# Final layer norm in the combine block: apply step moved from the vector engine to the scalar engine, with a per-row offset and reworked signals

A Trainium2 kernel in raw Bass, reviewed for correctness before it was run.

## The reference

~~~python
import numpy as np
import jax
import jax.numpy as jnp
def _softmax(x, axis=-1):
    return jax.nn.softmax(x, axis=axis)
def _gelu(x):
    return jax.nn.gelu(x, approximate=True)
def _silu(x):
    return jax.nn.silu(x)
def _sigmoid(x):
    return jax.nn.sigmoid(x)
def _layernorm(x, axis=-1, eps=1e-05):
    m = jnp.mean(x, axis=axis, keepdims=True)
    v = jnp.var(x, axis=axis, keepdims=True)
    return (x - m) / jnp.sqrt(v + eps)
def _scatter_add(tgt, idx, src, axis=0):
    return tgt.at[idx].add(src)
def _segment_sum(src, seg, n):
    return jax.ops.segment_sum(src, seg, n)
kernel_name = 'mk_seq_postln_d2_jaxref_r8_59ee39'
def setup_inputs(seed: int=0):
    np.random.seed(seed)
    _w = jnp.asarray
    def _L0_attn_setup():
        import jax, jax.numpy as jnp
        import numpy as np
        D_MODEL = 256
        D_STATE = 64
        EXPAND = 2
        N_HEADS = 64
        NGROUPS = 1
        CHUNK = 32
        D_INNER = EXPAND * D_MODEL
        HEAD_DIM = D_INNER // N_HEADS
        BC = NGROUPS * D_STATE
        D_PROJ = 2 * D_INNER + 2 * BC + 2 * N_HEADS + D_STATE // 2
        SCALE = D_STATE ** (-0.5)
        EPS = 1e-06
        BATCH, T = (2, 256)
        def _rms_norm(x):
            return x * jax.lax.rsqrt(jnp.mean(x * x, axis=-1, keepdims=True) + EPS)
        def _rope_pairs(x, cos, sin):
            h = x.shape[-1] // 2
            x1, x2 = (x[..., :h], x[..., h:])
            return jnp.concatenate([x1 * cos - x2 * sin, x1 * sin + x2 * cos], axis=-1)
        def _segsum(v):
            L = v.shape[-1]
            cs = jnp.cumsum(v, axis=-1)
            d = cs[..., :, None] - cs[..., None, :]
            mask = jnp.tril(jnp.ones((L, L), dtype=bool))
            return jnp.where(mask, d, -jnp.inf)
        def _ssd_chunked(x, A, Bm, Cm, dt):
            b, Tt, H, P = x.shape
            rep = H // NGROUPS
            Bh = jnp.repeat(Bm, rep, axis=2)
            Ch = jnp.repeat(Cm, rep, axis=2) * SCALE
            c = Tt // CHUNK
            xd = (x * dt[..., None]).reshape(b, c, CHUNK, H, P)
            Bh = Bh.reshape(b, c, CHUNK, H, D_STATE)
            Ch = Ch.reshape(b, c, CHUNK, H, D_STATE)
            dA = (dt * A).reshape(b, c, CHUNK, H)
            Acs = jnp.cumsum(dA, axis=2)
            Lm = jnp.exp(_segsum(jnp.moveaxis(dA, 3, 2)))
            Y_diag = jnp.einsum('bclhn,bcshn,bchls,bcshp->bclhp', Ch, Bh, Lm, xd)
            decay_states = jnp.exp(Acs[:, :, -1:, :] - Acs)
            states = jnp.einsum('bclhn,bclh,bclhp->bchpn', Bh, decay_states, xd)
            chunk_decay = jnp.exp(Acs[:, :, -1])
            def step(h, inp):
                dec, s = inp
                return (h * dec[:, :, None, None] + s, h)
            h0 = jnp.zeros((b, H, P, D_STATE), x.dtype)
            _, prev = jax.lax.scan(step, h0, (jnp.moveaxis(chunk_decay, 1, 0), jnp.moveaxis(states, 1, 0)))
            prev = jnp.moveaxis(prev, 0, 1)
            Y_off = jnp.einsum('bclhn,bchpn,bclh->bclhp', Ch, prev, jnp.exp(Acs))
            return (Y_diag + Y_off).reshape(b, Tt, H, P)
        key = jax.random.key(seed)
        k = jax.random.split(key, 4)
        x = jax.random.normal(k[0], (BATCH, T, D_MODEL), dtype=jnp.float32)
        W_in = jax.random.normal(k[1], (D_MODEL, D_PROJ), dtype=jnp.float32) * D_MODEL ** (-0.5)
        W_out = jax.random.normal(k[2], (D_INNER, D_MODEL), dtype=jnp.float32) * D_INNER ** (-0.5)
        A_log = jnp.zeros((N_HEADS,), jnp.float32)
        dt_bias = jnp.zeros((N_HEADS,), jnp.float32)
        B_norm_bias = jnp.ones((NGROUPS, D_STATE), jnp.float32)
        C_norm_bias = jnp.ones((NGROUPS, D_STATE), jnp.float32)
        return {'x': x, 'W_in': W_in, 'A_log': A_log, 'dt_bias': dt_bias, 'B_norm_bias': B_norm_bias, 'C_norm_bias': C_norm_bias, 'W_out': W_out}
    _L0_attn_in = _L0_attn_setup()
    def _L0_ffn_setup():
        import jax, jax.numpy as jnp
        import numpy as np
        DIM = 256
        HID = 704
        ZERO_POINT = 128.0
        def _qlinear(x, wq, scale):
            W = (wq.astype(jnp.float32) - ZERO_POINT) * scale[:, None]
            return jnp.einsum('bsd,hd->bsh', x, W)
        key = jax.random.key(seed)
        ks = jax.random.split(key, 7)
        B, S = (4, 256)
        sg = jax.random.uniform(ks[1], (HID,)) * (0.02 / np.sqrt(DIM)) + 0.0001
        su = jax.random.uniform(ks[3], (HID,)) * (0.02 / np.sqrt(DIM)) + 0.0001
        sd = jax.random.uniform(ks[5], (DIM,)) * (0.02 / np.sqrt(HID)) + 0.0001
        return {'x': jax.random.normal(ks[0], (B, S, DIM), dtype=jnp.float32), 'wq_gate': jax.random.randint(ks[2], (HID, DIM), 0, 32, dtype=jnp.int32), 's_gate': sg, 'wq_up': jax.random.randint(ks[4], (HID, DIM), 0, 32, dtype=jnp.int32), 's_up': su, 'wq_down': jax.random.randint(ks[6], (DIM, HID), 0, 32, dtype=jnp.int32), 's_down': sd}
    _L0_ffn_in = _L0_ffn_setup()
    def _L1_attn_setup():
        import jax, jax.numpy as jnp
        import numpy as np
        EPS = 1.1920929e-07
        def _rms(x):
            return x * jax.lax.rsqrt(jnp.mean(x * x, axis=-1, keepdims=True) + EPS)
        key = jax.random.key(seed)
        k0, k1, k2, k3 = jax.random.split(key, 4)
        B, S, D, DFF = (4, 256, 256, 1024)
        x = jax.random.normal(k0, (B, S, D), dtype=jnp.float32)
        w_qkv = jax.random.normal(k1, (3 * D, D), dtype=jnp.float32) * 0.02
        w_swiglu = jax.random.normal(k2, (2 * DFF, D), dtype=jnp.float32) * 0.02
        w_out = jax.random.normal(k3, (D, DFF), dtype=jnp.float32) * 0.02
        return {'x': x, 'w_qkv': w_qkv, 'w_swiglu': w_swiglu, 'w_out': w_out}
    _L1_attn_in = _L1_attn_setup()
    def _L1_ffn_setup():
        import jax, jax.numpy as jnp
        import numpy as np
        E, K = (16, 4)
        C, H = (256, 448)
        B, T = (2, 64)
        STD = 0.02
        key = jax.random.key(seed)
        ks = jax.random.split(key, 5)
        x = jax.random.normal(ks[0], (B, T, C), jnp.float32)
        W_up = jax.random.normal(ks[1], (E, H, C), jnp.float32) * STD
        W_gate = jax.random.normal(ks[2], (E, H, C), jnp.float32) * STD
        W_down = jax.random.normal(ks[3], (E, C, H), jnp.float32) * STD
        gate_inp = jax.random.normal(ks[4], (E, C), jnp.float32) * STD
        return {'x': x, 'W_up': W_up, 'W_gate': W_gate, 'W_down': W_down, 'gate_inp': gate_inp}
    _L1_ffn_in = _L1_ffn_setup()
    _d = {'L0_attn_x': _L0_attn_in['x'], 'L0_attn_W_in': _L0_attn_in['W_in'], 'L0_attn_A_log': _L0_attn_in['A_log'], 'L0_attn_dt_bias': _L0_attn_in['dt_bias'], 'L0_attn_B_norm_bias': _L0_attn_in['B_norm_bias'], 'L0_attn_C_norm_bias': _L0_attn_in['C_norm_bias'], 'L0_attn_W_out': _L0_attn_in['W_out'], 'L0_ffn_wq_gate': _L0_ffn_in['wq_gate'], 'L0_ffn_s_gate': _L0_ffn_in['s_gate'], 'L0_ffn_wq_up': _L0_ffn_in['wq_up'], 'L0_ffn_s_up': _L0_ffn_in['s_up'], 'L0_ffn_wq_down': _L0_ffn_in['wq_down'], 'L0_ffn_s_down': _L0_ffn_in['s_down'], 'L1_attn_w_qkv': _L1_attn_in['w_qkv'], 'L1_attn_w_swiglu': _L1_attn_in['w_swiglu'], 'L1_attn_w_out': _L1_attn_in['w_out'], 'L1_ffn_W_up': _L1_ffn_in['W_up'], 'L1_ffn_W_gate': _L1_ffn_in['W_gate'], 'L1_ffn_W_down': _L1_ffn_in['W_down'], 'L1_ffn_gate_inp': _L1_ffn_in['gate_inp']}
    _x0 = _d['L0_attn_x']
    _d['L0_attn_x'] = jax.random.normal(jax.random.fold_in(jax.random.key(seed), 1), (16, 256, 256), dtype=_x0.dtype)
    del _x0
    return _d
def reference(L0_attn_x, L0_attn_W_in, L0_attn_A_log, L0_attn_dt_bias, L0_attn_B_norm_bias, L0_attn_C_norm_bias, L0_attn_W_out, L0_ffn_wq_gate, L0_ffn_s_gate, L0_ffn_wq_up, L0_ffn_s_up, L0_ffn_wq_down, L0_ffn_s_down, L1_attn_w_qkv, L1_attn_w_swiglu, L1_attn_w_out, L1_ffn_W_up, L1_ffn_W_gate, L1_ffn_W_down, L1_ffn_gate_inp):
    def _L0_attn_ref(x, W_in, A_log, dt_bias, B_norm_bias, C_norm_bias, W_out):
        import jax, jax.numpy as jnp
        import numpy as np
        D_MODEL = 256
        D_STATE = 64
        EXPAND = 2
        N_HEADS = 64
        NGROUPS = 1
        CHUNK = 32
        D_INNER = EXPAND * D_MODEL
        HEAD_DIM = D_INNER // N_HEADS
        BC = NGROUPS * D_STATE
        D_PROJ = 2 * D_INNER + 2 * BC + 2 * N_HEADS + D_STATE // 2
        SCALE = D_STATE ** (-0.5)
        EPS = 1e-06
        BATCH, T = (2, 256)
        def _rms_norm(x):
            return x * jax.lax.rsqrt(jnp.mean(x * x, axis=-1, keepdims=True) + EPS)
        def _rope_pairs(x, cos, sin):
            h = x.shape[-1] // 2
            x1, x2 = (x[..., :h], x[..., h:])
            return jnp.concatenate([x1 * cos - x2 * sin, x1 * sin + x2 * cos], axis=-1)
        def _segsum(v):
            L = v.shape[-1]
            cs = jnp.cumsum(v, axis=-1)
            d = cs[..., :, None] - cs[..., None, :]
            mask = jnp.tril(jnp.ones((L, L), dtype=bool))
            return jnp.where(mask, d, -jnp.inf)
        def _ssd_chunked(x, A, Bm, Cm, dt):
            b, Tt, H, P = x.shape
            rep = H // NGROUPS
            Bh = jnp.repeat(Bm, rep, axis=2)
            Ch = jnp.repeat(Cm, rep, axis=2) * SCALE
            c = Tt // CHUNK
            xd = (x * dt[..., None]).reshape(b, c, CHUNK, H, P)
            Bh = Bh.reshape(b, c, CHUNK, H, D_STATE)
            Ch = Ch.reshape(b, c, CHUNK, H, D_STATE)
            dA = (dt * A).reshape(b, c, CHUNK, H)
            Acs = jnp.cumsum(dA, axis=2)
            Lm = jnp.exp(_segsum(jnp.moveaxis(dA, 3, 2)))
            Y_diag = jnp.einsum('bclhn,bcshn,bchls,bcshp->bclhp', Ch, Bh, Lm, xd)
            decay_states = jnp.exp(Acs[:, :, -1:, :] - Acs)
            states = jnp.einsum('bclhn,bclh,bclhp->bchpn', Bh, decay_states, xd)
            chunk_decay = jnp.exp(Acs[:, :, -1])
            def step(h, inp):
                dec, s = inp
                return (h * dec[:, :, None, None] + s, h)
            h0 = jnp.zeros((b, H, P, D_STATE), x.dtype)
            _, prev = jax.lax.scan(step, h0, (jnp.moveaxis(chunk_decay, 1, 0), jnp.moveaxis(states, 1, 0)))
            prev = jnp.moveaxis(prev, 0, 1)
            Y_off = jnp.einsum('bclhn,bchpn,bclh->bclhp', Ch, prev, jnp.exp(Acs))
            return (Y_diag + Y_off).reshape(b, Tt, H, P)
        b, Tt, _ = x.shape
        proj = x @ W_in
        d, bc, nh = (D_INNER, BC, N_HEADS)
        z = proj[..., :d]
        x_raw = proj[..., d:2 * d]
        B_mat = proj[..., 2 * d:2 * d + bc].reshape(b, Tt, NGROUPS, D_STATE)
        C_mat = proj[..., 2 * d + bc:2 * d + 2 * bc].reshape(b, Tt, NGROUPS, D_STATE)
        dt_raw = proj[..., 2 * d + 2 * bc:2 * d + 2 * bc + nh]
        lambda_raw = proj[..., 2 * d + 2 * bc + nh:2 * d + 2 * bc + 2 * nh]
        theta_raw = proj[..., 2 * d + 2 * bc + 2 * nh:]
        x_raw = jax.nn.silu(x_raw)
        B_mat = _rms_norm(B_mat) * B_norm_bias
        C_mat = _rms_norm(C_mat) * C_norm_bias
        A = -jnp.exp(A_log)
        dt = jnp.clip(jax.nn.softplus(dt_raw + dt_bias), 0.0001, 0.5)
        dt_mean = jnp.mean(dt, axis=-1, keepdims=True)
        cum = -jnp.cumsum(dt_mean * theta_raw, axis=1)
        cos = jnp.cos(cum)[:, :, None, :]
        sin = jnp.sin(cum)[:, :, None, :]
        B_mat = _rope_pairs(B_mat, cos, sin)
        C_mat = _rope_pairs(C_mat, cos, sin)
        xh = x_raw.reshape(b, Tt, N_HEADS, HEAD_DIM)
        lam = jax.nn.sigmoid(lambda_raw)
        alpha = jnp.exp(A * dt)
        x_gamma = xh * lam[..., None]
        x_shift = jnp.pad(xh[:, :-1], ((0, 0), (1, 0), (0, 0), (0, 0)))
        x_beta = x_shift * ((1.0 - lam) * alpha)[..., None]
        B_shift = jnp.pad(B_mat[:, :-1], ((0, 0), (1, 0), (0, 0), (0, 0)))
        y = _ssd_chunked(x_gamma, A, B_mat, C_mat, dt) + _ssd_chunked(x_beta, A, B_shift, C_mat, dt)
        y = y.reshape(b, Tt, D_INNER)
        y = _rms_norm(y) * jax.nn.silu(z)
        return y @ W_out
    def _L0_ffn_ref(x, wq_gate, s_gate, wq_up, s_up, wq_down, s_down):
        import jax, jax.numpy as jnp
        import numpy as np
        DIM = 256
        HID = 704
        ZERO_POINT = 128.0
        def _qlinear(x, wq, scale):
            W = (wq.astype(jnp.float32) - ZERO_POINT) * scale[:, None]
            return jnp.einsum('bsd,hd->bsh', x, W)
        gate = _qlinear(x, wq_gate, s_gate)
        gate = jax.nn.silu(gate)
        up = _qlinear(x, wq_up, s_up)
        return _qlinear(gate * up, wq_down, s_down)
    def _L1_attn_ref(x, w_qkv, w_swiglu, w_out):
        import jax, jax.numpy as jnp
        import numpy as np
        EPS = 1.1920929e-07
        def _rms(x):
            return x * jax.lax.rsqrt(jnp.mean(x * x, axis=-1, keepdims=True) + EPS)
        qkv = _rms(x) @ w_qkv.T
        q, k, v = jnp.split(qkv, 3, axis=-1)
        q = _rms(q)
        k = _rms(k)
        w = jnp.exp(k)
        kv_cum = jnp.cumsum(w * v, axis=1)
        w_cum = jnp.cumsum(w, axis=1)
        y = jax.nn.sigmoid(q) * (kv_cum / (w_cum + 1e-06))
        uv = y @ w_swiglu.T
        u, g = jnp.split(uv, 2, axis=-1)
        return x + u * jax.nn.silu(g) @ w_out.T
    def _L1_ffn_ref(x, W_up, W_gate, W_down, gate_inp):
        import jax, jax.numpy as jnp
        import numpy as np
        E, K = (16, 4)
        C, H = (256, 448)
        B, T = (2, 64)
        STD = 0.02
        b, t, c = x.shape
        xf = x.reshape(b * t, c)
        logits = xf @ gate_inp.T
        topv, topi = jax.lax.top_k(logits, K)
        w = jax.nn.softmax(topv.astype(jnp.float32), axis=-1).astype(x.dtype)
        n = xf.shape[0]
        dense_w = jnp.zeros((n, E), x.dtype).at[jnp.arange(n)[:, None], topi].set(w)
        u = jnp.einsum('nc,ehc->neh', xf, W_up)
        g = jnp.einsum('nc,ehc->neh', xf, W_gate)
        h = jax.nn.silu(g) * u
        y = jnp.einsum('neh,ech,ne->nc', h, W_down, dense_w)
        return y.reshape(b, t, c)
    x = L0_attn_x
    x = _layernorm(x + _L0_attn_ref(x, L0_attn_W_in, L0_attn_A_log, L0_attn_dt_bias, L0_attn_B_norm_bias, L0_attn_C_norm_bias, L0_attn_W_out), axis=-1)
    x = _layernorm(x + _L0_ffn_ref(x, L0_ffn_wq_gate, L0_ffn_s_gate, L0_ffn_wq_up, L0_ffn_s_up, L0_ffn_wq_down, L0_ffn_s_down), axis=-1)
    x = _layernorm(x + _L1_attn_ref(x, L1_attn_w_qkv, L1_attn_w_swiglu, L1_attn_w_out), axis=-1)
    x = _layernorm(x + _L1_ffn_ref(x, L1_ffn_W_up, L1_ffn_W_gate, L1_ffn_W_down, L1_ffn_gate_inp), axis=-1)
    return x
_drawn_inputs = setup_inputs
def setup_inputs(seed=0):
    import zlib
    import numpy as np
    out = dict(_drawn_inputs(seed))
    spreads = {'L0_attn_A_log': (0.0, 0.1),
     'L0_attn_dt_bias': (0.0, 0.638),
     'L0_attn_B_norm_bias': (1.0, 0.2),
     'L0_attn_C_norm_bias': (1.0, 0.2)}
    factors = {'L0_ffn_s_gate': 8.0,
     'L0_ffn_s_up': 8.0,
     'L0_ffn_s_down': 8.0,
     'L1_attn_w_qkv': 8.0,
     'L1_attn_w_swiglu': 8.0,
     'L1_attn_w_out': 8.0,
     'L1_ffn_W_up': 4.958,
     'L1_ffn_W_gate': 5.001,
     'L1_ffn_W_down': 4.922,
     'L1_ffn_gate_inp': 5.655}
    for name, (base, spread) in spreads.items():
        noise = np.random.default_rng([zlib.crc32(name.encode()), seed]).standard_normal(out[name].shape)
        drawn = base * np.exp(spread * noise) if base else spread * noise
        out[name] = jnp.asarray(drawn.astype(out[name].dtype))
    for name, factor in factors.items():
        out[name] = (out[name] * factor).astype(out[name].dtype)
    return out
~~~

## The kernel before

This version passed the check below.

Parts that the change does not touch are left out, as marked.

~~~python
from contextlib import ExitStack
import numpy as np
import concourse.bass as bass
from concourse import mybir
F32 = mybir.dt.float32
BF16 = mybir.dt.bfloat16
I32 = mybir.dt.int32
U32 = mybir.dt.uint32
ALU = mybir.AluOpType
ACT = mybir.ActivationFunctionType
AX_X = mybir.AxisListType.X
P = 128
T = 256
NT = T // P
D = 256
DC = D // P
DI = 512
H = 64
HD = DI // H
N = 64
REST = 2 * N + 2 * H + N // 2
LV = 7
FH = 704
FJ = (FH + P - 1) // P
SH = 1024
SJ = SH // P
NE = 16
TOPK = 4
EH = 448
EC = 112
EJ = EH // EC
WP = 6
UN = 8
US = 4
MAGIC = 1.5 * 2.0 ** 23
LN_EPS = 1e-5
RMS_EPS = 1.1920929e-07
TWO_PI_HI = 6.28125
TWO_PI_LO = 2.0 * np.pi - 6.28125
DT_MIN, DT_MAX = 0.0001, 0.5
DVE_A, DVE_B = 20, 16
SUFFIX, PREFIX, STRICT, ONES, SHIFT, EDGE, IDENT = range(LV, LV + 7)
# ... lines 43 to 63 left out
class Signal:
# ... lines 65 to 68 left out
    def before(self, s):
        return s * self.per
def later(s, n=1):
    return not isinstance(s, int) or s >= n
class Carrier:
# ... lines 74 to 95 left out
ORDER = (["F1", "D8", "F2", "B1T", "F4.0", "C7", "B1.0", "C7L", "B1.1", "WH.0", "F4.1", "B1.2", "F4.2", "B1.3", "WL.0", "B1.4"]
# ... lines 97 to 100 left out
SHIFT_OF = {"N": 1, "W": 0, "F": 0, "A": 0, "B": -1, "C": -2, "D": -3}
def run_skewed(eng, nseq, pieces):
    def one_round(i):
        for name in ORDER:
            s = i + SHIFT_OF[name[0]]
            whole, _, k = name.partition(".")
            if whole in pieces and (not isinstance(i, int) or 0 <= s < nseq):
                pieces[whole](s, *([int(k)] if k else []))
    first, end = 3, max(3, nseq - 1)
    for i in range(-1, first):
        one_round(i)
    if end > first:
        with eng.Fori(first, end) as i:
            one_round(i)
    for i in range(end, nseq + 3):
        one_round(i)
def weight_piece(k):
# ... lines 118 to 121 left out
def build(nc, ins, out):
    nseq = ins["x"].shape[0] // T
    ntok = nseq * T
    cap = ntok + P
    ntile = tile_count(ntok)
    nslot = (NE + 1) * cap
    meta_dram = nc.dram_tensor("meta_dram", [nslot, 4], U32).ap()
    x3_dram = nc.dram_tensor("x3_dram", [ntok, D], F32).ap()
    sums_dram = [nc.dram_tensor(f"sums_dram{n}", [ntok + P, D], F32).ap() for n in range(2)]
    split_ug = nc.dram_tensor("split_ug", [NE, P, 2, DC, 2 * EH], BF16).ap()
    split_dn = nc.dram_tensor("split_dn", [NE, EC, 2, EJ, D], BF16).ap()
    assert nseq == NE
    with ExitStack() as whole:
        ident = whole.enter_context(nc.sbuf_tensor("ident", [P, P], F32))
        waited = whole.enter_context(nc.semaphore("waited"))
        small = whole.enter_context(nc.sbuf_tensor("small", [P, ins["small"].shape[1]], F32))
        base = whole.enter_context(nc.sbuf_tensor("base", [P, NE], F32))
        layers_block(nc, ins, nseq, cap, ident, waited, small, base, meta_dram, x3_dram, sums_dram, split_ug, split_dn)
        experts_block(nc, ntok, cap, ntile, ident, waited, small, base, meta_dram, x3_dram, sums_dram, split_ug, split_dn)
        combine_block(nc, nseq, waited, sums_dram, out)
SM_P, SM_E, SM_TRI, SM_I = 0, 1, 1 + NE, 1 + NE + NE * NE
def small_constants(ntile):
# ... lines 144 to 154 left out
def layers_block(nc, ins, nseq, cap, ident, waited, small, base, meta_dram, x3_dram, sums_dram, split_ug, split_dn):
    with ExitStack() as ctx:
        def sb(name, shape, dt=F32):
            return ctx.enter_context(nc.sbuf_tensor(name, shape, dt))
        def sig(name, per):
            return Signal(ctx.enter_context(nc.semaphore(name)), per)
# ... lines 161 to 253 left out
        pa = ctx.enter_context(nc.psum_tensor("pa", [P, 4, 512], F32))
        pb = ctx.enter_context(nc.psum_tensor("pb", [P, 4, 512], F32))
# ... lines 256 to 370 left out
        def _(sp):
# ... lines 372 to 374 left out
            def load_x(s):
                if later(s):
                    sp.wait_ge(z_projected.sem, z_projected.before(s))
                sp.dma_start(xT[:, :, :], ins["xT"].rearrange("(c p) t -> p c t", p=P)[:, :, bass.ds(s * T, T)]
                             ).then_inc(xT_in.sem, 16)
            def load_rows(s):
                if later(s):
                    sp.wait_ge(x1_ready.sem, x1_ready.before(s))
                sp.dma_start(x_row[:, :, :], ins["x"][bass.ds(s * T, T), :].rearrange("(t p) d -> p t d", p=P)
                             ).then_inc(x_row_in.sem, 16)
                if isinstance(s, int) and s == 0:
# ... lines 386 to 391 left out
                    for sums in sums_dram:
                        sp.dma_start(sums[nseq * T:nseq * T + P, :], nothing[:, 0:D]).then_inc(sums_cleared.sem, 16)
                    sp.wait_ge(padding_in.sem, padding_in.at(0))
                    for e in range(NE + 1):
# ... lines 396 to 413 left out
            def store_piece(e, k):
# ... lines 415 to 425 left out
                elif not isinstance(e, int) or e + 1 < NE:
                    load_piece(e + 1, k + 2 - WP)
            run_skewed(sp, nseq, {"N0": load_x, "F1": load_rows, "C7": store_x3, "WL": store_piece})
            for n in range(2):
                sp.wait_ge(piece_stored[n].sem, piece_stored[n].at(NE - 1))
            sp.wait_ge(sums_cleared.sem, sums_cleared.at(0))
            sp.wait_ge(x3_stored.sem, x3_stored.at(nseq - 1))
        @block.tensor
        def _(pe):
# ... lines 435 to 442 left out
            def f1(s):
                if isinstance(s, int) and s == 0:
                    pe.wait_ge(setup_loaded.sem, setup_loaded.at(0))
                pe.wait_ge(xT_in.sem, xT_in.at(s))
                if later(s):
                    pe.wait_ge(ynT_ready.sem, ynT_ready.before(s))
                project(s, 2 * DI, REST, 0, rest_projected)
            def f2(s):
                if later(s):
                    pe.wait_ge(norm1[0].sem, norm1[0].before(s))
                project(s, DI, DI, 2, x_projected)
# ... lines 454 to 541 left out
            def b2(s):
                if later(s):
                    pe.wait_ge(meta_ready.sem, meta_ready.before(s))
                pe.wait_ge(ffn_h.sem, ffn_h.at(s, FJ - 1))
# ... lines 546 to 605 left out
            def c8(s):
# ... lines 607 to 612 left out
                mm(pb[:, 3, 2 * NE:3 * NE], ones, chosen[:, 1, :], start=False, stop=True
                   ).then_inc(counted.sem, 1)
            run_skewed(pe, nseq, {"F1": f1, "F2": f2, "F3": f3, "A2": a2, "A2L": a2_late, "A3": a3, "A3L": a3_late,
                                  "A4": a4, "A5": a5, "A6": a6, "B1T": b1_first, "B1": b1, "B2": b2, "B3T": b3_first,
                                  "B3": b3, "B4": b4, "B5T": b5_first, "B5": b5, "B6": b6, "C7": c7, "C7L": c7_late, "C8": c8})
        @block.scalar
        def _(act):
# ... lines 620 to 673 left out
            def b1(s, j):
# ... lines 675 to 678 left out
                act_f(sg[0:rows, j % 2, :], pb[0:rows, 1 + j % 2, 0:T], ACT.Silu,
                      scale=s_gu[0:rows, 0, j:j + 1]).then_inc(ffn_silu.sem, 1)
            def b3_first(s):
                transposed(x2_transposed, x2T_ready, s)
            def b3(s):
# ... lines 684 to 690 left out
                for t in range(NT):
                    act_f(wv[:, t, 0, :], pb[:, 1 + t, D:2 * D], ACT.Exp, scale=qk_ss[:, t, 1:2]
                          ).then_inc(k_exp.sem, 1)
                for t in range(NT):
                    act_f(eq[:, t, :], pb[:, 1 + t, 0:D], ACT.Exp, scale=qk_ss[:, t, 0:1]).then_inc(q_exp.sem, 1)
            def b5_first(s):
                transposed(yc_transposed, ycT_ready, s)
# ... lines 698 to 711 left out
            def high(e, k):
                rows, width = weight_piece(k)[:2]
                act.wait_ge(piece_in[k % 2].sem, piece_in[k % 2].at(e, 16 * (k // 2 + 1)))
                if k >= 2:
                    act.wait_ge(piece_stored[k % 2].sem, piece_stored[k % 2].at(e, 16 * (k // 2)))
                elif later(e):
                    act.wait_ge(piece_stored[k % 2].sem, piece_stored[k % 2].before(e))
                act_f(w_parts[0:rows, k % 2, 0, 0:width], w_stage[0:rows, k % 2, 0:width], ACT.Copy
                      ).then_inc(piece_high.sem, 1)
            run_skewed(act, nseq, {"WH": high, "F1": f1, "F2": f2, "F3": f3, "F4": f4, "A2": a2, "A2L": a2_late, "A3": a3,
                                   "A3L": a3_late, "A5": a5, "B1T": b1_first, "B1": b1, "B3T": b3_first, "B3": b3, "B5T": b5_first,
                                   "B5": b5, "C7": c7, "C7L": c7_late, "C8": c8})
        @block.gpsimd
        def _(pool):
# ... lines 726 to 733 left out
            def root_mean(chain, ap, n, eps):
                carrier.take()
                chain.step(nc.gpsimd.tensor_scalar(ap, ap, 1.0 / n, eps, ALU.mult, ALU.add))
                return nc.gpsimd.tensor_tensor(ap, ap, exponent(ap), ALU.pow)
            def deviation(chain, norm, mv, s):
                pool.wait_ge(norm[0].sem, norm[0].at(s))
                carrier.take()
                chain.step(nc.gpsimd.tensor_scalar(mv[:, :, 1:2], mv[:, :, 1:2], 1e-5, None, ALU.add))
                nc.gpsimd.tensor_tensor(mv[:, :, 1:2], mv[:, :, 1:2], power[:, 0:NT].unsqueeze(2), ALU.pow
                                        ).then_inc(norm[1].sem, 1)
            def f1(s):
                pa_.start(s)
# ... lines 746 to 797 left out
            def d8(s):
# ... lines 799 to 802 left out
                for t in range(NT):
                    for j in range(TOPK):
                        nc.gpsimd.indirect_dma_start(
                            out=meta_dram, out_offset=bass.IndirectOffsetOnAxis(ap=slot[:, t, j:j + 1], axis=0),
                            in_=meta[:, t, j, :], in_offset=None).then_inc(meta_stored.sem, 16)
            run_skewed(pool, nseq, {"F1": f1, "A2": a2, "A3L": a3_late, "A3M": a3_rest, "A4": a4, "A5": a5, "A6": a6, "B2": b2,
                                    "B3": b3, "B6": b6, "D8": d8})
            pool.wait_ge(meta_stored.sem, meta_stored.at(nseq - 1))
        @block.vector
        def _(dve):
# ... lines 813 to 842 left out
            def f4(s, k):
# ... lines 844 to 862 left out
                ca.step(vec.tensor_reduce(dtm[:, :], dt[:, :, :], AX_X, ALU.add))
                vec.tensor_tensor(q[:, :, :], dt[:, :, :], ld[:, :, :], ALU.subtract)
                for t in range(NT):
                    last = vec.tensor_scalar(dth[:, t, :], rest[:, t, REST - N // 2:REST], dtm[:, t:t + 1], 1.0 / H,
                                             ALU.mult, ALU.mult)
                last.then_inc(steps_ready.sem, 1)
            def a2(s):
# ... lines 870 to 874 left out
                ca.step(vec.tensor_scalar(turns[:, :, :, :], ang[:, :, :, :], float(0.5 / np.pi), MAGIC,
                                          ALU.mult, ALU.add))
                ca.step(vec.tensor_scalar(turns[:, :, :, :], turns[:, :, :, :], MAGIC, None, ALU.subtract))
                flat = "p t c n -> p (t c n)"
                an, tu = ang[:, :, :, :].rearrange(flat), turns[:, :, :, :].rearrange(flat)
# ... lines 880 to 891 left out
                vec.tensor_tensor(bcr[:, :, :, 0:half], bct[:, :, :, 0:half], bcu[:, :, :, half:N], ALU.add)
                vec.tensor_tensor(bcr[:, :, :, half:N], bct[:, :, :, half:N], bcu[:, :, :, 0:half], ALU.subtract
                                  ).then_inc(roped.sem, 1)
                dve.wait_ge(roped.sem, roped.at(s))
# ... lines 896 to 922 left out
            def a6(s):
# ... lines 924 to 926 left out
                ca.step(vec.tensor_tensor(r1[:, :, :], x_row[:, :, :], pa[:, 2, :].rearrange("p (t d) -> p t d", t=NT),
                                          ALU.add))
                if later(s):
                    dve.wait_ge(x2_ready.sem, x2_ready.before(s))
                layer_norm(ca, s, r1, st1, mv1, norm1, x1, x1_ready)
                ca.end()
                if isinstance(s, int) and s == 0:
# ... lines 934 to 945 left out
                    vec.tensor_tensor(w_down[0:r, FJ - 1, :], w_down[0:r, FJ - 1, :], s_down[0:r, :],
                                      ALU.mult).then_inc(dequantised.sem, 1)
            def statistics(chain, src, stats, mv, norm):
                for t in range(NT):
                    last = vec.bn_stats(stats[:, t, :], src[:, t, :])
                chain.step(last)
                carrier.take()
                for t in range(NT):
                    last = vec.bn_aggr(mv[:, t, :], stats[:, t, :])
                last.then_inc(norm[0].sem, 1)
            def layer_norm(chain, s, src, stats, mv, norm, to, done):
                statistics(chain, src, stats, mv, norm)
                dve.wait_ge(norm[1].sem, norm[1].at(s))
                for t in range(NT):
                    vec.tensor_scalar(to[:, t, :], src[:, t, :], mv[:, t, 0:1], mv[:, t, 1:2], ALU.subtract, ALU.mult
                                      ).then_inc(done.sem, 1)
            def b1(s, j):
# ... lines 963 to 973 left out
            def b2_late(s):
                dve.wait_ge(norm2[1].sem, norm2[1].at(s))
                for o, to, done in ((NT, x2n, x2n_ready), (0, x2, x2_ready)):
                    for t in range(NT):
                        vec.tensor_scalar(to[:, t, :], r2[:, t, :], mv2[:, t, 0:1], scales[:, o + t:o + t + 1],
                                          ALU.subtract, ALU.mult).then_inc(done.sem, 1)
            def b3(s):
                dve.wait_ge(v_projected.sem, v_projected.at(s))
# ... lines 982 to 1001 left out
            def b6(s, t):
# ... lines 1003 to 1005 left out
                cb_.step(vec.scalar_tensor_tensor(r2[:, :, :], x2[:, :, :], 2.0,
                                                  pb[:, 3, :].rearrange("p (t d) -> p t d", t=NT), ALU.mult, ALU.add))
                if later(s):
                    dve.wait_ge(x3_stored.sem, x3_stored.before(s))
                layer_norm(cb_, s, r2, st2, mv2, norm3, x3, x3_ready)
            def c7_late(s):
# ... lines 1012 to 1020 left out
                vec.tensor_tensor(ez[:, :, :], top[:, :, 0:TOPK], top[:, :, 0:1].broadcast_to([P, NT, TOPK]),
                                  ALU.subtract).then_inc(gap_ready.sem, 1)
                dve.wait_ge(gap_ready.sem, gap_ready.at(s))
                cb_.step(vec.tensor_copy(topf[:, :, :], topi[:, :, 0:TOPK]))
# ... lines 1025 to 1031 left out
            def c8(s):
# ... lines 1033 to 1035 left out
                cb_.step(vec.reciprocal(esum[:, :], esum[:, :]))
                if later(s):
                    dve.wait_ge(meta_stored.sem, meta_stored.before(s))
                vec.tensor_tensor(meta[:, :, :, 2].bitcast(F32), ez[:, :, :], spread(esum[:, :], 2, TOPK), ALU.mult)
# ... lines 1040 to 1055 left out
            def low(e, k):
                rows, width = weight_piece(k)[:2]
                dve.wait_ge(piece_high.sem, piece_high.at(e, k + 1))
                vec.tensor_tensor(w_parts[0:rows, k % 2, 1, 0:width], w_stage[0:rows, k % 2, 0:width],
                                  w_parts[0:rows, k % 2, 0, 0:width], ALU.subtract).then_inc(piece_low.sem, 1)
            run_skewed(dve, nseq, {"WL": low, "F1": f1, "F2": f2, "F4": f4, "A2": a2, "A2L": a2_late, "AU": decayed, "A4": a4, "A5": a5,
                                   "A6": a6, "B1": b1, "B2": b2, "B2L": b2_late, "B3": b3, "B4": b4, "B5": b5,
                                   "B6": b6, "C7L": c7_late, "C8": c8})
def heads(ap):
    return ap.rearrange("p t (h d) -> p t h d", d=HD)
def experts_block(nc, ntok, cap, ntile, ident, waited, small, base, meta_dram, x3_dram, sums_dram, split_ug, split_dn):
    XS = UN // 2
    with ExitStack() as ctx:
        def sb(name, shape, dt=F32):
            return ctx.enter_context(nc.sbuf_tensor(name, shape, dt))
        def sig(name, per):
            return Signal(ctx.enter_context(nc.semaphore(name)), per)
# ... lines 1073 to 1090 left out
        pu = ctx.enter_context(nc.psum_tensor("pu", [P, 4, 512], F32))
        ph = ctx.enter_context(nc.psum_tensor("ph", [P, 2, 512], F32))
        px = ctx.enter_context(nc.psum_tensor("px", [P, 512], F32))
        py = ctx.enter_context(nc.psum_tensor("py", [P, 512], F32))
# ... lines 1095 to 1131 left out
        def _(sp):
            carrier = Carrier(sp, waited)
            def load_meta(r, m):
                i = UN * r + m
                if later(i, UN):
                    sp.wait_ge(y_stored[m % 2].sem, y_stored[m % 2].at(UN // 2 * (r - 1) + m // 2))
                carrier.take()
# ... lines 1139 to 1147 left out
        def _(pe):
            mm = nc.tensor.matmul
            def transpose_x(r, m):
                i = UN * r + m
                pe.wait_ge(x_in[m % XS].sem, x_in[m % XS].at(2 * r + m // XS))
                if later(i):
                    pe.wait_ge(x_split.sem, x_split.before(i))
                for c in range(DC):
                    last = nc.tensor.transpose(px[:, c * P:(c + 1) * P], xin[:, m % XS, c * P:(c + 1) * P], ident)
                last.then_inc(x_transposed.sem, 1)
            def up_gate(r, m):
# ... lines 1159 to 1162 left out
                if isinstance(i, int) and i < NE:
                    pe.wait_ge(weights_in[group_of[i]].sem, weights_in[group_of[i]].at(0))
                if later(i, 2):
                    pe.wait_ge(hid_ready.sem, hid_ready.at(i - 2))
                for w in range(2):
# ... lines 1168 to 1175 left out
            def transpose_h(r, m):
                i = UN * r + m
                b = m % 2
                pe.wait_ge(hid_ready.sem, hid_ready.at(i))
                if later(i, 2):
                    pe.wait_ge(h_split.sem, h_split.at(i - 2))
                for j in range(EJ):
                    last = nc.tensor.transpose(ph[0:EC, b, j * P:(j + 1) * P], hid[:, b, j * EC:(j + 1) * EC], ident)
                last.then_inc(h_transposed.sem, 1)
            def down(r, m):
                i = UN * r + m
                b = m % 2
                e = pe.value_load(table[0:1, 0, bass.ds(i, 1)], min_val=0, max_val=NE - 1)
                pe.wait_ge(h_split.sem, h_split.at(i))
                if later(i):
                    pe.wait_ge(y_ready.sem, y_ready.before(i))
                n = 0
                for j in range(EJ):
                    for hp, wp in ((0, 0), (0, 1), (1, 0)):
                        last = mm(py[:, 0:D], hh[:, b, hp, j, :], w_dn[:, bass.ds(e, 1), wp, j, :],
                                  start=n == 0, stop=n == 3 * EJ - 1)
                        n += 1
                last.then_inc(down_done.sem, 1)
            pe.wait_ge(table_ready.sem, table_ready.at(0))
            def step(r, m):
                parts(r, m, 0, run=up_gate)
                parts(r, m, -1, run=transpose_h)
                parts(r, m, 2, run=transpose_x)
                parts(r, m, -2, run=down)
            steps(pe, step, -2, ntile + 2)
        @block.scalar
        def _(act):
            act_f = nc.scalar.activation
            def x_part(r, m):
                i = UN * r + m
                act.wait_ge(x_transposed.sem, x_transposed.at(i))
                if later(i, 2):
                    act.wait_ge(ug_done.sem, ug_done.at(i - 2))
                act_f(xh[:, m % 2, 0, :, :].rearrange("p c l -> p (c l)"), px[:, 0:D], ACT.Copy
                      ).then_inc(x_high.sem, 1)
            for e in range(NE):
                act.dma_start(w_ug[:, e, :, :, :].rearrange("p h c n -> p (h c n)"),
                              split_ug[e].rearrange("p h c n -> p (h c n)")).then_inc(weights_in[group_of[e]].sem, 16)
                act.dma_start(w_dn[:, e, :, :, :].rearrange("p h j d -> p (h j d)"),
                              split_dn[e].rearrange("p h j d -> p (h j d)")).then_inc(weights_in[group_of[e]].sem, 16)
            def gate_part(r, m):
                i = UN * r + m
                act.wait_ge(ug_done.sem, ug_done.at(i))
                if later(i):
                    act.wait_ge(hid_ready.sem, hid_ready.before(i))
                act_f(gate, pu[:, 2 * (m % 2) + 1, 0:EH], ACT.Silu).then_inc(gate_ready.sem, 1)
            def h_part(r, m):
                i = UN * r + m
                act.wait_ge(h_transposed.sem, h_transposed.at(i))
                if later(i, 2):
                    act.wait_ge(down_done.sem, down_done.at(i - 2))
                act_f(hh[:, m % 2, 0, :, :].rearrange("p j l -> p (j l)"), ph[0:EC, m % 2, :], ACT.Copy
                      ).then_inc(h_high.sem, 1)
            def step(r, m):
                parts(r, m, 0, run=gate_part)
                parts(r, m, -1, run=h_part)
                parts(r, m, 2, run=x_part)
            steps(act, step, -2, ntile + 2)
        @block.vector
        def _(dve):
            vec = nc.vector
            chain = Chain(dve, list_step.sem, list_step.per)
            chain.step(vec.tensor_scalar(tiles_of[:, :], base[:, :], 1.0 / P, (P - 1) / P - 0.5 + 0.5 / P,
                                         ALU.mult, ALU.add))
            chain.step(vec.tensor_scalar(tiles_of[:, :], tiles_of[:, :], MAGIC, None, ALU.add))
            chain.step(vec.tensor_scalar(tiles_of[:, :], tiles_of[:, :], MAGIC, 1.0, ALU.subtract, ALU.max))
            chain.step(vec.tensor_tensor(tri[:, :, :], small[:, SM_TRI:SM_I].rearrange("p (a b) -> p a b", a=NE),
                                         spread(tiles_of[:, :], 1, NE), ALU.mult))
            chain.step(vec.tensor_reduce(upto[:, :], tri[:, :, :], AX_X, ALU.add))
            number = small[0:1, SM_I:SM_I + ntile]
            chain.step(vec.tensor_tensor(passed[:, :, :], spread(upto[0:1, :], 1, ntile), spread(number, 2, NE), ALU.is_le))
            chain.step(vec.tensor_reduce(tile_e[:, :], passed[:, :, :], AX_X, ALU.add))
            chain.step(vec.tensor_tensor(passed[:, :, :], passed[:, :, :], spread(tiles_of[0:1, :], 1, ntile), ALU.mult))
            chain.step(vec.tensor_reduce(tile_o[:, :], passed[:, :, :], AX_X, ALU.add))
            chain.step(vec.tensor_tensor(tile_o[:, :], number, tile_o[:, :], ALU.subtract))
            chain.step(vec.tensor_scalar(tile_o[:, :], tile_o[:, :], float(P), None, ALU.mult))
            chain.step(vec.scalar_tensor_tensor(tile_o[:, :], tile_e[:, :], float(cap), tile_o[:, :], ALU.mult, ALU.add))
            chain.end()
            vec.tensor_scalar(table[:, 0, :], tile_e[:, :], float(NE - 1), None, ALU.min)
            vec.tensor_scalar(table[:, 1, :], tile_o[:, :], float(NE * cap), None, ALU.min).then_inc(table_ready.sem, 1)
            def x_part(r, m):
                i = UN * r + m
                dve.wait_ge(x_high.sem, x_high.at(i))
                vec.tensor_tensor(xh[:, m % 2, 1, :, :].rearrange("p c l -> p (c l)"), px[:, 0:D],
                                  xh[:, m % 2, 0, :, :].rearrange("p c l -> p (c l)"), ALU.subtract
                                  ).then_inc(x_split.sem, 1)
            def hidden(r, m):
                i = UN * r + m
                dve.wait_ge(gate_ready.sem, gate_ready.at(i))
                if later(i, 2):
                    dve.wait_ge(h_transposed.sem, h_transposed.at(i - 2))
                vec.tensor_tensor(hid[:, m % 2, :], pu[:, 2 * (m % 2), 0:EH], gate, ALU.mult
                                  ).then_inc(hid_ready.sem, 1)
            def h_part(r, m):
                i = UN * r + m
                dve.wait_ge(h_high.sem, h_high.at(i))
                vec.tensor_tensor(hh[:, m % 2, 1, :, :].rearrange("p j l -> p (j l)"), ph[0:EC, m % 2, :],
                                  hh[:, m % 2, 0, :, :].rearrange("p j l -> p (j l)"), ALU.subtract
                                  ).then_inc(h_split.sem, 1)
            def y_part(r, m):
                i = UN * r + m
                dve.wait_ge(down_done.sem, down_done.at(i))
                if later(i, 2):
                    dve.wait_ge(y_stored[m % 2].sem, y_stored[m % 2].at(UN // 2 * r + m // 2 - 1))
                vec.tensor_scalar(yo[:, m % 2, :], py[:, 0:D], meta[:, m, 2:3].bitcast(F32), None, ALU.mult
                                  ).then_inc(y_ready.sem, 1)
            def step(r, m):
                parts(r, m, 0, run=hidden)
                parts(r, m, -1, run=h_part)
                parts(r, m, 2, run=x_part)
                parts(r, m, -2, run=y_part)
            steps(dve, step, -2, ntile + 2)
        @block.gpsimd
        def _(pool):
            carrier = Carrier(pool, waited)
            def gather(r, m):
                i = UN * r + m
                pool.wait_ge(meta_in[m].sem, meta_in[m].at(r))
                if later(i, XS):
                    pool.wait_ge(x_transposed.sem, x_transposed.at(i - XS))
                carrier.take()
                nc.gpsimd.indirect_dma_start(
                    out=xin[:, m % XS, :], out_offset=None, in_=x3_dram,
                    in_offset=bass.IndirectOffsetOnAxis(ap=meta[:, m, 1:2], axis=0)
                ).then_inc(x_in[m % XS].sem, 16)
            def scatter(r, m):
                i = UN * r + m
                pool.wait_ge(y_ready.sem, y_ready.at(i))
                carrier.take()
                nc.gpsimd.indirect_dma_start(
                    out=sums_dram[m % 2], out_offset=bass.IndirectOffsetOnAxis(ap=meta[:, m, 0:1], axis=0),
                    in_=yo[:, m % 2, :], in_offset=None, compute_op=ALU.add
                ).then_inc(y_stored[m % 2].sem, 16)
            def step(r, m):
                parts(r, m, -3, run=scatter)
                parts(r, m, 4, run=gather)
            gather(0, 0)
            gather(0, 1)
            steps(pool, step, -2, ntile + 3)
            for n in range(2):
                pool.wait_ge(y_stored[n].sem, y_stored[n].at(ntile // 2 - 1))
def combine_block(nc, nseq, waited, sums_dram, out):
    CS = 4 if nseq % 4 == 0 else 1
    with ExitStack() as ctx:
        def sb(name, shape, dt=F32):
            return ctx.enter_context(nc.sbuf_tensor(name, shape, dt))
        def sig(name, per):
            return Signal(ctx.enter_context(nc.semaphore(name)), per)
        rows = sb("rows", [P, CS, 2, NT, D])
        res = sb("res", [P, CS, NT, D])
        st = sb("st", [P, NT, 6])
        mv = sb("mv", [P, CS, NT, 2])
        fin = sb("fin", [P, CS, NT, D])
        loaded = [sig(f"loaded{n}", 32) for n in range(CS)]
        summed = sig("summed", 1)
        norm_step = sig("norm_step", 1)
        power = sb("power_c", [P, 1])
        power_set = sig("power_set", 1)
        shifted = sig("shifted_c", 1)
        variance_ready = sig("variance_ready", 1)
        deviation_ready = sig("deviation_ready", 1)
        normed = sig("normed", 1)
        stored = [sig(f"stored{n}", 16) for n in range(CS)]
        block = ctx.enter_context(nc.Block())
        def sequences(eng, run):
            for i in range(min(2 * CS, nseq)):
                run(i, i % CS, i // CS)
            if nseq > 2 * CS:
                with eng.Fori(2, nseq // CS) as r:
                    for m in range(CS):
                        run(CS * r + m, m, r)
        @block.sync
        def _(sp):
            def load(i, m, r):
                if later(i, CS):
                    sp.wait_ge(normed.sem, normed.at(i - CS))
                for n, sums in enumerate(sums_dram):
                    sp.dma_start(rows[:, m, n, :, :], sums[bass.ds(i * T, T), :].rearrange("(t p) d -> p t d", p=P)
                                 ).then_inc(loaded[m].sem, 16)
            sequences(sp, load)
        @block.gpsimd
        def _(pool):
            carrier = Carrier(pool, waited)
            nc.gpsimd.memset(power[:, :], -0.5).then_inc(power_set.sem, 1)
            pool.wait_ge(power_set.sem, power_set.at(0))
            def deviation(i, m, r):
                pool.wait_ge(variance_ready.sem, variance_ready.at(i))
                carrier.take()
                nc.gpsimd.tensor_scalar(mv[:, m, :, 1:2], mv[:, m, :, 1:2], LN_EPS, None, ALU.add
                                        ).then_inc(shifted.sem, 1)
                pool.wait_ge(shifted.sem, shifted.at(i))
                nc.gpsimd.tensor_tensor(mv[:, m, :, 1:2], mv[:, m, :, 1:2], spread(power[:, :], 1, NT), ALU.pow
                                        ).then_inc(deviation_ready.sem, 1)
            sequences(pool, deviation)
        @block.vector
        def _(dve):
            vec = nc.vector
            chain = Chain(dve, norm_step.sem, norm_step.per)
            carrier = Carrier(dve, waited)
            def sums(i, m, r):
                chain.start(i)
                dve.wait_ge(loaded[m].sem, loaded[m].at(r))
                vec.tensor_tensor(res[:, m, :, :], rows[:, m, 0, :, :], rows[:, m, 1, :, :], ALU.add
                                  ).then_inc(summed.sem, 1)
                dve.wait_ge(summed.sem, summed.at(i))
                for t in range(NT):
                    last = vec.bn_stats(st[:, t, :], res[:, m, t, :])
                chain.step(last)
                carrier.take()
                for t in range(NT):
                    last = vec.bn_aggr(mv[:, m, t, :], st[:, t, :])
                last.then_inc(variance_ready.sem, 1)
                chain.end()
            def norm(i, m, r):
                dve.wait_ge(deviation_ready.sem, deviation_ready.at(i))
                if later(i, CS):
                    dve.wait_ge(stored[m].sem, stored[m].at(r - 1))
                for t in range(NT):
                    last = vec.tensor_scalar(fin[:, m, t, :], res[:, m, t, :], mv[:, m, t, 0:1], mv[:, m, t, 1:2],
                                             ALU.subtract, ALU.mult)
                last.then_inc(normed.sem, 1)
            def step(i, m, r):
                sums(i, m, r)
                if later(i):
                    norm(i - 1, (m - 1) % CS, r + (m - 1) // CS)
            sequences(dve, step)
            norm(nseq - 1, CS - 1, nseq // CS - 1)
        @block.scalar
        def _(act):
            def store(i, m, r):
                act.wait_ge(normed.sem, normed.at(i))
                act.dma_start(out[bass.ds(i * T, T), :].rearrange("(t p) d -> p t d", p=P), fin[:, m, :, :]
                              ).then_inc(stored[m].sem, 16)
            sequences(act, store)
            for m in range(CS):
                act.wait_ge(stored[m].sem, stored[m].at(nseq // CS - 1))
def host_arrays(i):
    def a(name):
        return np.asarray(i[name])
    x = a("L0_attn_x").reshape(-1, D)
    pad = FJ * P - FH
    s_gu = np.stack([np.pad(a(f"L0_ffn_s_{n}"), (0, pad)).reshape(FJ, P).T for n in ("gate", "up")], 1)
    return {
        "x": x, "xT": x.T,
        "w_in": a("L0_attn_W_in"), "w_out": a("L0_attn_W_out"),
        "a_log": np.broadcast_to(a("L0_attn_A_log"), (P, H)),
        "dt_bias": np.broadcast_to(a("L0_attn_dt_bias"), (P, H)),
        "bc_bias": np.broadcast_to(np.concatenate([a("L0_attn_B_norm_bias"), a("L0_attn_C_norm_bias")], 0), (P, 2, N)),
        "w_gate": a("L0_ffn_wq_gate").T, "w_up": a("L0_ffn_wq_up").T, "w_down": a("L0_ffn_wq_down").T,
        "s_gu": s_gu, "s_down": np.broadcast_to(a("L0_ffn_s_down"), (P, D)),
        "w_qkv": a("L1_attn_w_qkv").T, "w_sw": a("L1_attn_w_swiglu").T, "w_so": a("L1_attn_w_out").T,
        "w_route": a("L1_ffn_gate_inp").T,
        "w_ug": np.concatenate([a("L1_ffn_W_up").transpose(0, 2, 1), a("L1_ffn_W_gate").transpose(0, 2, 1)], 2),
        "w_dn": a("L1_ffn_W_down").transpose(0, 2, 1),
        "empty": empty_slots(x.shape[0]),
        "matrices": constant_matrices(), "small": small_constants(tile_count(x.shape[0])),
    }
def kernel(**inputs):
    import concourse.bacc as _bacc
    from concourse.bass_utils import run_bass_kernel_spmd as _run
    arrays = {f"in_{n}": np.ascontiguousarray(v) for n, v in host_arrays(inputs).items()}
    nc = _bacc.Bacc("TRN2", target_bir_lowering=False, num_devices=1)
    args = {n[3:]: nc.dram_tensor(n, v.shape, mybir.dt.from_np(v.dtype), kind="ExternalInput").ap()
            for n, v in arrays.items()}
    shape = np.asarray(inputs["L0_attn_x"]).shape
    out = nc.dram_tensor("out", [shape[0] * shape[1], D], F32, kind="ExternalOutput").ap()
    build(nc, args, out)
    r = _run(nc, [arrays], core_ids=[0])
    return r.results[0]["out"].reshape(shape)
~~~

## The change

The last block adds the two expert sum buffers and layer-normalises each sequence. The change takes the wide subtract-and-scale pass off the vector engine: that engine now computes only a small offset, minus mean times inverse deviation, and the scalar engine applies `Identity(scale * x + offset)` just before it stores the result. `deviation_ready` now counts two stages per sequence, the power on gpsimd and the offset on the vector engine. The load of `rows` is released as soon as the sum has been taken, so it can run further ahead.

~~~diff
--- before.py
+++ after.py
@@ -1329,17 +1329,18 @@
         rows = sb("rows", [P, CS, 2, NT, D])
         res = sb("res", [P, CS, NT, D])
         st = sb("st", [P, NT, 6])
         mv = sb("mv", [P, CS, NT, 2])
+        offset = sb("offset", [P, CS, NT, 1])
         fin = sb("fin", [P, CS, NT, D])
         loaded = [sig(f"loaded{n}", 32) for n in range(CS)]
         summed = sig("summed", 1)
         norm_step = sig("norm_step", 1)
         power = sb("power_c", [P, 1])
         power_set = sig("power_set", 1)
         shifted = sig("shifted_c", 1)
         variance_ready = sig("variance_ready", 1)
-        deviation_ready = sig("deviation_ready", 1)
+        deviation_ready = sig("deviation_ready", 2)
         normed = sig("normed", 1)
         stored = [sig(f"stored{n}", 16) for n in range(CS)]
         block = ctx.enter_context(nc.Block())
         def sequences(eng, run):
@@ -1352,9 +1353,9 @@
         @block.sync
         def _(sp):
             def load(i, m, r):
                 if later(i, CS):
-                    sp.wait_ge(normed.sem, normed.at(i - CS))
+                    sp.wait_ge(summed.sem, summed.at(i - CS))
                 for n, sums in enumerate(sums_dram):
                     sp.dma_start(rows[:, m, n, :, :], sums[bass.ds(i * T, T), :].rearrange("(t p) d -> p t d", p=P)
                                  ).then_inc(loaded[m].sem, 16)
             sequences(sp, load)
@@ -1379,8 +1380,10 @@
             carrier = Carrier(dve, waited)
             def sums(i, m, r):
                 chain.start(i)
                 dve.wait_ge(loaded[m].sem, loaded[m].at(r))
+                if later(i, CS):
+                    dve.wait_ge(normed.sem, normed.at(i - CS))
                 vec.tensor_tensor(res[:, m, :, :], rows[:, m, 0, :, :], rows[:, m, 1, :, :], ALU.add
                                   ).then_inc(summed.sem, 1)
                 dve.wait_ge(summed.sem, summed.at(i))
                 for t in range(NT):
@@ -1390,25 +1393,28 @@
                 for t in range(NT):
                     last = vec.bn_aggr(mv[:, m, t, :], st[:, t, :])
                 last.then_inc(variance_ready.sem, 1)
                 chain.end()
-            def norm(i, m, r):
-                dve.wait_ge(deviation_ready.sem, deviation_ready.at(i))
-                if later(i, CS):
-                    dve.wait_ge(stored[m].sem, stored[m].at(r - 1))
-                for t in range(NT):
-                    last = vec.tensor_scalar(fin[:, m, t, :], res[:, m, t, :], mv[:, m, t, 0:1], mv[:, m, t, 1:2],
-                                             ALU.subtract, ALU.mult)
-                last.then_inc(normed.sem, 1)
+            def offsets(i, m, r):
+                dve.wait_ge(deviation_ready.sem, deviation_ready.at(i, 1))
+                vec.scalar_tensor_tensor(offset[:, m, :, :], mv[:, m, :, 0:1], -1.0, mv[:, m, :, 1:2], ALU.mult, ALU.mult
+                                         ).then_inc(deviation_ready.sem, 1)
             def step(i, m, r):
                 sums(i, m, r)
                 if later(i):
-                    norm(i - 1, (m - 1) % CS, r + (m - 1) // CS)
+                    offsets(i - 1, (m - 1) % CS, r + (m - 1) // CS)
             sequences(dve, step)
-            norm(nseq - 1, CS - 1, nseq // CS - 1)
+            offsets(nseq - 1, CS - 1, nseq // CS - 1)
         @block.scalar
         def _(act):
             def store(i, m, r):
+                act.wait_ge(deviation_ready.sem, deviation_ready.at(i))
+                if later(i, CS):
+                    act.wait_ge(stored[m].sem, stored[m].at(r - 1))
+                for t in range(NT):
+                    last = nc.scalar.activation(fin[:, m, t, :], res[:, m, t, :], ACT.Identity, scale=mv[:, m, t, 1:2],
+                                                bias=offset[:, m, t, :])
+                last.then_inc(normed.sem, 1)
                 act.wait_ge(normed.sem, normed.at(i))
                 act.dma_start(out[bass.ds(i * T, T), :].rearrange("(t p) d -> p t d", p=P), fin[:, m, :, :]
                               ).then_inc(stored[m].sem, 16)
             sequences(act, store)
~~~

## The check

The check is the build for the chip, then a run in the instruction-level simulator with its race detector on. The run must end, and the outputs must be finite and agree with the reference within bounds. The ways it can end:

A. it passes
B. a data race: two accesses to the same memory (SBUF, PSUM or DRAM) that nothing orders, a PSUM bank conflict among them
C. a semaphore race: a wait that different increments can meet, or an increment or clear that is not ordered with a wait and can change what the wait sees
D. deadlock or hang: instructions wait on each other for ever, whether the build finds the cycle, the simulator stops, or the run times out
E. NaN or inf turns up in an output or on the way
F. wrong values: finite, but they differ from the reference by more than the check allows
G. a read of memory that was never written or still holds another tile's data, or an access out of bounds
H. the build refuses the kernel: no space, an operand or instruction that the hardware rules do not allow, or a check of the builder such as low-precision accumulation
I. the chip stops the program with an error

## The review, before the run

`CS` is 4 and `nseq` is 16. Eight sequences are unrolled and eight run in `Fori(2, 4)`. From its uses elsewhere, `at(i)` is `per*i + per` and `at(i, n)` is `per*i + n`.

**`deviation_ready`, the greatest risk.** It now has two producers. Gpsimd adds one per sequence after the `pow`, and the vector engine adds one per sequence after `scalar_tensor_tensor` writes `offset`. There are two waits. The vector engine waits for `at(i, 1)`, which is 2i+1. The scalar engine waits for `at(i)`, which is 2i+2.

The count is sound only if the increments alternate pool(0), offset(0), pool(1), offset(1). The vector program does not enforce that, because `step` runs `sums(i, m, r)` first and `offsets(i - 1, ...)` second. `sums(i)` raises `variance_ready`, which is all that gpsimd's `deviation(i)` needs. So pool(i) may increment before offset(i-1). Nothing makes gpsimd wait for that offset.

- Vector wait at 2i+1: when offsets(i) waits, the vector engine has given at most i increments. Reaching 2i+1 therefore needs at least i+1 from gpsimd, which includes pool(i). The data it reads is ready, although pool(i+1) may already be counted.
- Scalar wait at 2i+2, for i=0: the value needed is 2. pool(0) gives 1. `sums(1)` finishes and releases pool(1), while offsets(0) follows on the vector engine. Either pool(1) or offset(0) can bring the count to 2. If pool(1) does, the scalar engine reads `bias=offset[:, 0, t, :]` before it is written. The general case is i+2 pool increments plus i offset increments, which is also 2i+2. From i=4 on, the same early pass would read the offset of sequence i-4.
- The last sequence is safe, since no pool increment follows it. The other fifteen are exposed.

In likely timing the offset wins. It is one tiny vector instruction after `bn_aggr`, while gpsimd needs two dependent instructions. That makes finite, correct values plausible, but it is not an order. A race detector that asks which increments can meet a wait should object. The resulting unordered read of `offset` is the data-race face of the same fault.

**`rows`.** The load now waits for `summed.at(i - CS)`. Only the addition reads `rows`, and `summed` is raised by it. Safe.

**`res`.** The scalar engine now reads it last. `sums(i)` waits for `normed.at(i - CS)` before overwriting, and `normed` is raised by the last activation of that sequence. Safe.

**`mv`.** `bn_aggr` of sequence i follows that same `normed` wait. The gpsimd update is ordered by `variance_ready` and `shifted`. Safe apart from the wait above.

**`offset` reuse.** offsets(i) follows `sums(i)` on the vector engine, which has waited for `normed.at(i - CS)`. The overwrite direction is covered; the first-use direction is not.

**`fin`.** The activation waits for `stored[m].at(r - 1)`, and the DMA waits for `normed.at(i)`. The closing waits on `stored` cover all four slots. Safe.

**Deadlock.** sums(i) needs normed(i-4), which needs offsets(i-4), issued in step i-3. The final offsets call supplies sequence 15. Total increments are 32 and the last scalar wait is 32. No cycle found.

**Shapes and rules.** `offset[:, m, t, :]` and `mv[:, m, t, 1:2]` are [P, 1] fp32 operands, as the Trainium skill's page "ScalarE: Activation LUTs" allows for bias and scale. The two SBUF inputs of the vector instruction start at the same partition. The new buffer is 32 bytes per partition. No PSUM is used here.

**Numerics.** x·r − mean·r equals (x − mean)·r up to fp32 rounding, and the rows are not large. Safe.

The place that deserves the least trust is the scalar engine's `act.wait_ge(deviation_ready.sem, deviation_ready.at(i))`.

A 16%, B 10%, C 67%, D 1%, E 1%, F 1%, G 2%, H 2%, I 0%.

Forecast: C.

## The result

The version failed with a semaphore race.

~~~text
SemaphoreRace: Pool (I-11131) increments semaphore 249:deviation_ready from 2 to 3 and is not ordered after Activation (I-11387)'s wait for it >= 2, which can be met by DVE (I-11220) (incremented it to 2) and also by this update: on hardware the wait may pass after either.
~~~

## The repair

A later version passed the same check. Against the failing version:

~~~diff
--- before.py
+++ after.py
@@ -1333,19 +1333,20 @@
         offset = sb("offset", [P, CS, NT, 1])
         fin = sb("fin", [P, CS, NT, D])
         loaded = [sig(f"loaded{n}", 32) for n in range(CS)]
         summed = sig("summed", 1)
         norm_step = sig("norm_step", 1)
         power = sb("power_c", [P, 1])
         power_set = sig("power_set", 1)
         shifted = sig("shifted_c", 1)
         variance_ready = sig("variance_ready", 1)
-        deviation_ready = sig("deviation_ready", 2)
+        deviation_ready = sig("deviation_ready", 1)
+        offset_ready = sig("offset_ready", 1)
         normed = sig("normed", 1)
         stored = [sig(f"stored{n}", 16) for n in range(CS)]
         block = ctx.enter_context(nc.Block())
         def sequences(eng, run):
             for i in range(min(2 * CS, nseq)):
                 run(i, i % CS, i // CS)
             if nseq > 2 * CS:
                 with eng.Fori(2, nseq // CS) as r:
                     for m in range(CS):
@@ -1389,31 +1390,31 @@
                 for t in range(NT):
                     last = vec.bn_stats(st[:, t, :], res[:, m, t, :])
                 chain.step(last)
                 carrier.take()
                 for t in range(NT):
                     last = vec.bn_aggr(mv[:, m, t, :], st[:, t, :])
                 last.then_inc(variance_ready.sem, 1)
                 chain.end()
             def offsets(i, m, r):
-                dve.wait_ge(deviation_ready.sem, deviation_ready.at(i, 1))
+                dve.wait_ge(deviation_ready.sem, deviation_ready.at(i))
                 vec.scalar_tensor_tensor(offset[:, m, :, :], mv[:, m, :, 0:1], -1.0, mv[:, m, :, 1:2], ALU.mult, ALU.mult
-                                         ).then_inc(deviation_ready.sem, 1)
+                                         ).then_inc(offset_ready.sem, 1)
             def step(i, m, r):
                 sums(i, m, r)
                 if later(i):
                     offsets(i - 1, (m - 1) % CS, r + (m - 1) // CS)
             sequences(dve, step)
             offsets(nseq - 1, CS - 1, nseq // CS - 1)
         @block.scalar
         def _(act):
             def store(i, m, r):
-                act.wait_ge(deviation_ready.sem, deviation_ready.at(i))
+                act.wait_ge(offset_ready.sem, offset_ready.at(i))
                 if later(i, CS):
                     act.wait_ge(stored[m].sem, stored[m].at(r - 1))
                 for t in range(NT):
                     last = nc.scalar.activation(fin[:, m, t, :], res[:, m, t, :], ACT.Identity, scale=mv[:, m, t, 1:2],
                                                 bias=offset[:, m, t, :])
                 last.then_inc(normed.sem, 1)
                 act.wait_ge(normed.sem, normed.at(i))
                 act.dma_start(out[bass.ds(i * T, T), :].rearrange("(t p) d -> p t d", p=P), fin[:, m, :, :]
                               ).then_inc(stored[m].sem, 16)
~~~

## Which parts matter

Each of these was run through the same check:

- only the part of the repair at lines 1342 to 1342 (from `deviation_ready = sig("deviation_ready", 2)`) of the failing version: read memory that it had not written, or went out of bounds ("RuntimeError: Attempt to read data for sbuf tensor offset (id: 117) accessed memory that's potentially conflicting with /   - w_ug (line 1070, ")
- the repair without its part at lines 1398 to 1400 (from `dve.wait_ge(deviation_ready.sem, deviation_ready.at(i, 1))`) of the failing version: failed with a data race ("RaceCondition: Single-core race (core 0) / READ(mv) without proper synchronization with prior op WRITE(mv) which is Pool instruction #876, but this READ is only synchronized with Pool instructions through #874. / Prior Instruction I-11131 :  PL TensorTensor wait:S[shifted_c]>=2 out=[dt.float32@mv_set+5:[[16, 128], [2, 2]]] in=[dt.float32@mv_set+5:[[16, 128], [2, 2]], dt.float32@power_c_set:[[1, 128], [0, 2], [1, 1]]] op=AluOpType.pow  update:S[deviation_ready]++1")
- the repair without its part at lines 1410 to 1410 (from `act.wait_ge(deviation_ready.sem, deviation_ready.at(i))`) of the failing version: read memory that it had not written, or went out of bounds ("RuntimeError: Attempt to read data for sbuf tensor offset (id: 117) accessed memory that's potentially conflicting with /   - w_ug (line 1070, ")

## Why

**The fault.** In the failing version one semaphore counts two producers. `deviation_ready = sig("deviation_ready", 2)` is raised by gpsimd after the `ALU.pow`, and by the vector engine after the `scalar_tensor_tensor` that writes `offset`. The scalar engine waits with `act.wait_ge(deviation_ready.sem, deviation_ready.at(i))`, which is 2i+2. For every sequence but the last, that total means "offset i is written" only if the increments alternate, and nothing makes them do so.

**Order of events, sequences 0 and 1.**

1. `sums(0)` raises `variance_ready` to 1, and gpsimd's power for sequence 0 takes `deviation_ready` to 1.
2. The vector engine's next `step` runs `sums(1)` before `offsets(0)`. `sums(1)` raises `variance_ready` to 2, which is all that gpsimd needs from the vector engine for sequence 1.
3. Two increments are now free to come in either order: `offsets(0)` on the vector engine and the power for sequence 1 on gpsimd. Either takes the count from 1 to 2.
4. The scalar engine's first wait is for 2.

The message is this case. In the simulated run DVE (I-11220) took the count to 2 and Pool (I-11131) took it to 3. The wait for 2 could have been met by the Pool update instead.

The sequence of I-11131 can be read from the second partial run, if the instruction name is the same in both builds. There I-11131 is the `pow`, it waits for `S[shifted_c]>=2`, and it writes from element 5 of `mv`. With four elements per slot, element 5 is the variance of slot 1, so this is sequence 1.

The vector engine's own wait for 2i+1 is sound. It has given at most i increments itself by then, so at least i+1 must come from gpsimd in its own order.

**What the repair does.** Each stage gets its own semaphore. `deviation_ready` has per 1 and only gpsimd raises it. `offset_ready` has per 1 and only the vector engine raises it. The scalar engine waits for `offset_ready.at(i)`, which only the first i+1 offsets can meet. Gpsimd's write of `mv` reaches the scalar engine through the vector engine's wait on `deviation_ready`. This is a cure, since the ambiguous count no longer exists.

**What the partial runs decide.** The runs show that the change in `offsets` and the change of the scalar engine's wait are both needed; no run leaves out the declarations alone, but the other two parts use `offset_ready`, so they need it too.

- Only the declarations changed: with per 1 the scalar engine's wait falls to i+1, so gpsimd's first increment meets it. `offset` is read before it is written, and the run stopped on bytes of `offset` that conflict with `w_ug`.
- Without the change in `offsets`: the vector engine still raises `deviation_ready`. `offsets(1)` then waits for 2, which gpsimd's first power plus the vector engine's own increment can meet. The run reported `READ(mv)` synchronised with Pool only through #874, while the write is #876. `offset_ready` would also never rise, but the run ended before that showed.
- Without the change of the scalar engine's wait: `offset` is read too early again, with the same message as in the first run.

The edit from `at(i, 1)` to `at(i)` inside `offsets` gives the same number at per 1, judging by how `at` is used elsewhere, since its body is left out. What matters in that part is the new target of the increment. The earlier release of `rows`, the added `normed` wait in `sums`, and the activation with scale and bias are the same in the repaired version and have no part in the fault.

**Not settled.** No run shows the Pool increment actually arriving first, so how often it would is unknown.

## On a chip

Yes, it could do harm: if gpsimd's power for the next sequence finishes before the small offset instruction, the scalar engine can pass its wait and use an unwritten or four-sequences-old `offset` as bias, giving wrong rows with no error. This rests on the code, on the message's "on hardware the wait may pass after either", and on the Trainium skill's "Trainium Architecture — The Big Picture", which says that engines run in parallel and are ordered only by semaphores. No chip run is shown, and the simulated order, up to the point where the run stopped, was the harmless one.

## The review in hindsight

The review was right, in letter and in place. The deciding step was to ask what gpsimd needs before it increments for sequence i+1. The review found that `sums(i, m, r)` comes before `offsets(i - 1, ...)` in `step`, and concluded: "Either pool(1) or offset(0) can bring the count to 2." The message names those two updates and that wait.

It also separated the sound wait from the unsound one by counting the vector engine's own increments, which leaves 2i+1 safe and 2i+2 open. Its guess that "In likely timing the offset wins" agrees with the simulated order, in which DVE made the count 2 and Pool made it 3. It did not let that likely timing stand in for an order, and it correctly placed the unordered read of `offset` as a consequence and not the first report.

No real flaw shows in the steps that bear on the result.

## What to carry to other kernels

When a change makes two engines raise the same semaphore, list for every wait each mix of increments that adds up to its value, and ask whether the faster producer can be one trip ahead. A per-trip total stands for the last stage only if the first stage cannot count its next trip before that stage has counted. In a skewed loop look at the order inside the step, because the call that releases the next trip may come before the call that closes the current one. One semaphore per producer removes the question of which producer met the wait, though increments of one producer that can complete out of order, such as those of DMAs in flight, still have to be checked. Declaration, increment and wait must all move together: the three partial runs show it for the increment and the wait.
